# A change to a kernel

A Trainium2 kernel in raw Bass. Each change is traced through the code before it is run; then its result is given, and at the end why.

## The inputs

From the reference program:

~~~python
kernel_name = 'mk_hybrid_d1_jaxref_r8_02cb15'
~~~

The reference program's inputs, by name, type and shape:

~~~text
L0_attn_a_x: float32 [2, 1024, 256]
L0_attn_a_w_qkv: float32 [256, 288]
L0_attn_a_b_qkv: float32 [288]
L0_attn_a_w_fc: float32 [256, 256]
L0_attn_a_b_fc: float32 [256]
L0_attn_b_Wq: float32 [256, 256]
L0_attn_b_Wk: float32 [256, 256]
L0_attn_b_Wv: float32 [256, 256]
L0_attn_b_Wo: float32 [256, 256]
L0_ffn_w12: float32 [8, 256, 256]
L0_ffn_w3: float32 [8, 256, 128]
L0_ffn_router_w: float32 [8, 256]
L0_ffn_expert_bias: float32 [8]
L0_ffn_sw1: float32 [1024, 256]
L0_ffn_sw2: float32 [1024, 256]
L0_ffn_sw3: float32 [256, 1024]
~~~

## The kernel

This version passes the check below. Parts that the changes do not touch are left out, as marked.

~~~python
from contextlib import ExitStack
import numpy as np
import concourse.bass as bass
from concourse import mybir
F32 = mybir.dt.float32
F32R = mybir.dt.float32r
BF16 = mybir.dt.bfloat16
U16 = mybir.dt.uint16
U32 = mybir.dt.uint32
ACT = mybir.ActivationFunctionType
ALU = mybir.AluOpType
AX = mybir.AxisListType
NB, N, E = 2, 1024, 256
H, D = 16, 16
P = 128
T = NB * N
TT = T // P
CH = 512
NCH = T // CH
TC = CH // P
KE = E // P
G = H // 4
STEPS = NB * G
QT = N // P
HALF = QT // 2
NEXP = 8
UNITS = 16
FS = UNITS * NCH
EPS = 1e-5
NEG = -1e30
ROWS = 96
ALIBI = 6
PRODUCTS = [(0, 0), (1, 0), (2, 0), (0, 1), (1, 1), (0, 2)]
RUNS = [(0, 3), (3, 5), (5, 6)]
SBANKS = 3
KM_BANKS = (0, 1, 2)
SU_BANKS = (3, 6, 7)
# ... lines 38 to 46 left out
SU = score_units()
NSU = len(SU) + 1
QUADS = [(kt, part) for kt in range(QT) for part in range(kt // HALF, 2)]
PIECES = 4 * len(QUADS)
LAST_QUAD = (QUADS.index((HALF - 1, 0)), QUADS.index((QT - 1, 1)))
# ... lines 52 to 74 left out
FC_BEHIND = {20 + 7 * t: t for t in range(4)}
PV_LAG = 2
PV_BEHIND = 1
INVERT_AT, DIVIDE_AT = (2, 20), (19, 33)
QKV = [[("kv", 0), ("q", 0), ("q", 1)],
       [("q", 0), ("q", 1), ("k", 0), ("k", 1), ("v", 0), ("v", 1)]]
SPLIT = [3, 4]
def qkv_index(l, c, m):
    return (l and NCH * len(QKV[0])) + len(QKV[l]) * c + m
def split_index(l, c, m):
    return (l and NCH * SPLIT[0]) + SPLIT[l] * c + m
def turns(l, s):
    return (l and len(range(s % SBANKS, STEPS, SBANKS))), s // SBANKS + 1
def wait(eng, sem, count):
    if not isinstance(count, int) or count > 0:
        eng.wait_ge(sem, count)
def split_product(pe, out, terms):
    for n, (lh, ll, rh, rl) in enumerate(terms):
        pe.matmul(out, lh, rh, start=n == 0, stop=False)
        pe.matmul(out, ll, rh, start=False, stop=False)
        last = pe.matmul(out, lh, rl, start=False, stop=n == len(terms) - 1)
    return last
def program(nc, x, w_a, b_a, fc_a, w_b, fc_b, w_units, router, ebias, iota, consts, slopes, krows, out):
# ... lines 98 to 100 left out
    w_b_v = w_b.rearrange("(k p) m -> p k m", p=P)
    router_v = router.rearrange("(k p) m -> p k m", p=P)
    q_parts = [nc.dram_tensor(f"q_parts{l}", (NB, 3, D, H, N), BF16).ap() for l in range(2)]
    inverses = nc.dram_tensor("inverses", (2 * STEPS, 2, 4, CH), F32).ap()
    k_parts = [nc.dram_tensor(f"k_parts{l}", (NB, 3, D, (1, H)[l], N), BF16).ap() for l in range(2)]
    with ExitStack() as ctx:
        def sb(name, shape, dt):
            return ctx.enter_context(nc.sbuf_tensor(name, shape, dt))
        def sem(name):
            return ctx.enter_context(nc.semaphore(name))
# ... lines 111 to 121 left out
        bias_a = sb("bias_a", [P, 3], F32)
        wraw = sb("wraw", [P, KE, 768], F32)
# ... lines 124 to 126 left out
        vp = sb("vp", [P, TT, H, 32], F32)
# ... lines 128 to 142 left out
        ctx.enter_context(nc.sbuf_tensor("arena", [P, base[-1] - nc.sbuf_base], mybir.dt.uint8))
        def region(r, plan):
            at, found = base[r], []
            for name, shape, dt in plan:
                found.append(nc.alloc_sbuf_tensor_at(name, shape, dt, offset=at))
                at += int(np.prod(shape[1:])) * (2 if dt == BF16 else 4)
            assert at <= base[r] + size[r], (name, at - base[r])
            return found
        (pt,) = region(0, [("pt", [P, 2, 4, N], F32)])
        xt_h, xt_l = region(0, [(f"xt_{n}", [P, KE, T], F32R) for n in "hl"])
        (ot,) = region(1, [("ot", [P, G, T], F32)])
        yb, yr, hml, sg8, sc, sel, eq0, eq1, top, idx, idf, ssum = region(1, [
            ("yb", [P, 2, CH], F32), ("yr", [P, 2, CH], F32), ("hml", [P, 2, 3, CH], BF16),
            ("sg8", [NEXP, NCH, CH], F32), ("sc", [P, TT, NEXP], F32), ("sel", [P, TT, NEXP], F32),
            ("eq0", [P, TT, NEXP], F32), ("eq1", [P, TT, NEXP], F32), ("top", [P, TT, 8], F32),
            ("idx", [P, TT, 8], U32), ("idf", [P, TT, 2], F32), ("ssum", [P, 2, TT], F32)])
        qs, ks = region(2, [(f"{n}s", [P, SBANKS, 4, N], BF16) for n in "qk"])
        wr, = region(2, [("wr", [P, 2, 768], F32)])
        wu_h, wu_l = (nc.alloc_sbuf_tensor_at(f"wu_{n}", [P, 2, 768], F32R, offset=base[2] + (6 + 6 * m) * kb)
# ... lines 162 to 166 left out
        st_ps = [ctx.enter_context(nc.psum_tensor(f"st_ps{n}", [P, N], F32)) for n in range(2)]
        o_ps = ctx.enter_context(nc.psum_tensor("o_ps", [P, N], F32))
        su_ps = [ctx.enter_context(nc.psum_tensor(f"su_ps{n}", [P, CH], F32)) for n in range(2)]
        bank = [st_ps[0][:, 0:CH], st_ps[0][:, CH:N], st_ps[1][:, 0:CH], st_ps[1][:, CH:N],
                o_ps[:, 0:CH], o_ps[:, CH:N], su_ps[0][:, :], su_ps[1][:, :]]
        x_in = [sem(f"x_in{c}") for c in range(NCH)]
        const_in, wraw_in, wfc_in, unit_in = sem("const_in"), sem("wraw_in"), sem("wfc_in"), [sem("unit_in0"), sem("unit_in1")]
        const_ready, w_split, unit_split, ones_set = sem("const_ready"), sem("w_split"), sem("unit_split"), sem("ones_set")
        ln_stats, ln_aggr, ln_var, ln_rstd, xn_done = (sem(n) for n in ("ln_stats", "ln_aggr", "ln_var", "ln_rstd", "xn_done"))
        tr_done, xth_done, xtl_done = sem("tr_done"), sem("xth_done"), sem("xtl_done")
        qkv_done, evac_done, vt_done, vc_done = sem("qkv_done"), sem("evac_done"), sem("vt_done"), sem("vc_done")
        part_step, parts_done, parts_out = sem("part_step"), sem("parts_done"), [sem("parts_out0"), sem("parts_out1")]
        stk_in = [sem(f"stk_in{n}") for n in range(SBANKS)]
        max_in = [sem(f"max_in{n}") for n in range(SBANKS)]
        keys_in = [sem("keys_in0"), sem("keys_in1")]
        su_ready, su_used, mc_done, nm_step, nm_done = (sem(n) for n in ("su_ready", "su_used", "mc_done", "nm_step", "nm_done"))
        st_ready, p_ready, pv_done, ou_done, inv_done, ot_done = (
            sem(n) for n in ("st_ready", "p_ready", "pv_done", "ou_done", "inv_done", "ot_done"))
# ... lines 185 to 191 left out
        def step_no(l, s):
            return STEPS * l + s
        def stk_count(l, s):
            before, own = turns(l, s)
            return 16 * (len(RUNS) * before + (len(RUNS), 2 * len(RUNS) + 1)[l] * own)
        def max_count(l, s):
            before, own = turns(l, s)
            return 16 * 3 * (before + own)
        def batch_parts_out(l, b):
            return 16 * split_index(l, NCH // NB * (b + 1), 0) // 2
        block = ctx.enter_context(nc.Block())
        @block.sync
        def _(sp):
            for c in range(NCH):
                sp.dma_start(xs[:, TC * c:TC * c + TC, :], x_v[:, TC * c:TC * c + TC, :]).then_inc(x_in[c], 16)
                if c == 0:
                    sp.dma_start(cst[:, :, :], consts).then_inc(const_in, 16)
                    sp.dma_start(wraw[:, :, 0:3 * P], w_a_v).then_inc(wraw_in, 16)
            sp.dma_start(bias_a[:, :], b_a).then_inc(const_in, 16)
            sp.dma_start(ebb[:, :], ebias.partition_broadcast(P)).then_inc(const_in, 16)
            sp.dma_start(iota8[:, :], iota).then_inc(const_in, 16)
            sp.dma_start(wfc[:, :, :], fc_a).then_inc(wfc_in, 16)
            sp.wait_ge(w_split, 2)
            sp.dma_start(wraw[:, :, 0:P], router_v).then_inc(wraw_in, 16)
            sp.wait_ge(w_split, 4)
            sp.dma_start(wraw[:, :, :], w_b_v).then_inc(wraw_in, 16)
            def send_parts(l, c):
                for m in range(SPLIT[l]):
                    kind, mt = QKV[l][m]
                    n = split_index(l, c, m)
                    sp.wait_ge(parts_done, n + 1)
                    parts = q_parts if kind == "q" else k_parts
                    b, late = divmod(c, NCH // NB)
                    dst = parts[l][b].rearrange("t d h n -> (d h) t n")
                    rows = D if kind == "kv" else P
                    sp.dma_start(dst[rows * mt:rows * mt + rows, :, CH * late:CH * late + CH],
                                 hml[0:rows, n % 2, :, :]).then_inc(parts_out[n % 2], 16)
            def load_stack(l, s):
                b, g = divmod(s, G)
                r = s % SBANKS
                if s >= SBANKS:
                    sp.wait_ge(st_ready, PIECES * (step_no(l, s - SBANKS) + 1))
                for first, end in RUNS:
                    for stack, parts in ((qs, q_parts), (ks, k_parts))[:1 + l]:
                        if parts is q_parts:
                            src = parts[l][b, 0:end - first, :, 4 * g:4 * g + 4, :]
                        else:
                            pk = PRODUCTS[first][1]
                            src = parts[l][b, pk:pk + 1, :, 4 * g:4 * g + 4, :].to_broadcast([end - first, D, 4, N])
                        sp.dma_start(stack[D * first:D * end, r, :, :], src).then_inc(stk_in[r], 16)
                if l:
                    sp.dma_start(qs[ROWS:ROWS + ALIBI, r, :, :].bitcast(U16),
                                 slopes[:, 4 * g:4 * g + 4, :]).then_inc(stk_in[r], 16)
# ... lines 245 to 269 left out
            def attention(l):
                if l:
                    sp.wait_ge(added, TC * FS)
                    load_key_rows()
                for c in range(NCH - 1):
                    send_parts(l, c)
                for b in range(NB):
                    for n in range(2):
                        sp.wait_ge(parts_out[n], batch_parts_out(l, b))
                    if l == 0:
                        load_keys(b)
                    if b == 0:
                        load_stack(l, 0)
                        send_parts(l, NCH - 1)
                        for s in range(1, SBANKS):
                            load_stack(l, s)
                send_maxima(l, 0)
                for s in range(STEPS):
                    S = step_no(l, s)
                    if s:
                        spread_inverses(S - 1, 0)
                        gather_sums(S - 1, 1)
                    if s >= 1 and s + 2 < STEPS:
                        load_stack(l, s + 2)
                    if s:
                        spread_inverses(S - 1, 1)
                    gather_sums(S, 0)
                    if s + 1 < STEPS:
                        send_maxima(l, s + 1)
                S = step_no(l, STEPS - 1)
                spread_inverses(S, 0)
                gather_sums(S, 1)
                spread_inverses(S, 1)
                if l == 0:
                    sp.wait_ge(fc_done, TT // 2)
                    sp.dma_start(wfc[:, :, :], fc_b).then_inc(wfc_in, 16)
            def experts(f):
                sp.wait_ge(st_ready, PIECES * STEPS * (f + 1))
                for u in range(2):
                    sp.dma_start(wr[:, u, :], w_units[u]).then_inc(unit_in[u], 16)
                with sp.Fori(1, UNITS // 2) as i:
                    for u in range(2):
                        sp.wait_ge(unit_split, 2 * (UNITS * f) + 4 * i + 2 * u - 2)
                        sp.dma_start(wr[:, u, :], w_units[2 * i + u]).then_inc(unit_in[u], 16)
            attention(0)
# ... lines 315 to 317 left out
            for c in range(NCH):
                sp.wait_ge(added, TC * (2 * FS - NCH + c + 1))
                sp.dma_start(out_v[:, TC * c:TC * c + TC, :], xs[:, TC * c:TC * c + TC, :]).then_inc(out_sent, 16)
            sp.wait_ge(out_sent, 16 * NCH)
        @block.gpsimd
        def _(pool):
            pool.memset(mhalf[:, :], -0.5).then_inc(ones_set, 1)
            pool.memset(zero[:, :], 0.0).then_inc(ones_set, 1)
            def rstds(p):
                for c in range(NCH):
                    t = slice(TC * c, TC * c + TC)
                    pool.wait_ge(ln_aggr, TT * p + TC * (c + 1))
                    pool.tensor_scalar(ve[:, t], mv[:, t, 1], EPS, None, ALU.add).then_inc(ln_var, 1)
                    pool.wait_ge(ln_var, NCH * p + c + 1)
                    pool.tensor_tensor(rstd[:, t], ve[:, t], mhalf[:, :], ALU.pow).then_inc(ln_rstd, 1)
            def split_weights(n, hi, lo, m):
                pool.wait_ge(wraw_in, 16 * (n + 1))
                pool.tensor_copy(hi, wraw[:, :, 0:m]).then_inc(w_split, 1)
                pool.wait_ge(w_split, 2 * n + 1)
                pool.tensor_tensor(lo, wraw[:, :, 0:m], hi.bitcast(F32), ALU.subtract).then_inc(w_split, 1)
            def split_unit(f, u, i):
                n = UNITS * f + 2 * i + u
                pool.wait_ge(unit_in[u], 16 * (UNITS // 2 * f + i + 1))
                if not isinstance(i, int):
                    pool.wait_ge(down_done, 4 * n - 4)
                pool.tensor_tensor(wu_h[:, u, :], wr[:, u, :], zero[:, :].to_broadcast([P, 768]), ALU.subtract).then_inc(unit_split, 1)
                pool.wait_ge(unit_split, 2 * n + 1)
                pool.tensor_tensor(wu_l[:, u, :], wr[:, u, :], wu_h[:, u, :].bitcast(F32), ALU.subtract).then_inc(unit_split, 1)
            def experts(f):
                for u in range(2):
                    split_unit(f, u, 0)
                with pool.Fori(1, UNITS // 2) as i:
                    for u in range(2):
                        split_unit(f, u, i)
            pool.wait_ge(ones_set, 4)
            split_weights(0, wp_h[:, :, 0:3 * P], wp_l[:, :, 0:3 * P], 3 * P)
            rstds(0)
            split_weights(1, rt_h[:, :, :], rt_l[:, :, :], P)
            pool.wait_ge(qkv_done, NCH * len(QKV[0]))
            split_weights(2, wp_h[:, :, :], wp_l[:, :, :], 768)
            rstds(1)
            experts(0)
            rstds(2)
            rstds(3)
            experts(1)
        @block.tensor
        def _(pe):
            def transpose_chunk(p, c):
                pe.wait_ge(xn_done, TT * p + TC * (c + 1))
                for k in range(KE):
                    n = KE * (NCH * p + c) + k
                    wait(pe, xtl_done, n - 3)
                    for t in range(TC):
                        last = pe.transpose(bank[n % 4][:, P * t:P * t + P], xn[:, c % 2, t, P * k:P * k + P], ident)
                    last.then_inc(tr_done, 1)
            def qkv(l):
                pe.wait_ge(w_split, 2 + 4 * l)
                if l:
                    pe.wait_ge(added, TC * FS)
                for c in range(NCH):
                    pe.wait_ge(xtl_done, KE * (NCH * 2 * l + c + 1))
                    tok = slice(CH * c, CH * c + CH)
                    for m, (kind, mt) in enumerate(QKV[l]):
                        n = qkv_index(l, c, m)
                        out_b = bank[4 + n % 4]
                        wait(pe, evac_done, n - 3)
                        if l == 0 and (n - 4) >= 0 and (n - 4) % 3 == 0:
                            pe.wait_ge(vc_done, (n - 4) // 3 + 1)
                        if kind == "v":
                            for t in range(2):
                                tt = TC * c + 2 * mt + t
                                ts = slice(P * tt, P * tt + P)
                                last = split_product(pe, out_b[:, E * t:E * t + E], [
                                    (xt_h[:, k, ts], xt_l[:, k, ts], wp_h[:, k, 2 * E:], wp_l[:, k, 2 * E:]) for k in range(KE)])
                        else:
                            col = P * (m if l == 0 else {"q": 0, "k": 2}[kind] + mt)
                            last = split_product(pe, out_b, [
                                (wp_h[:, k, col:col + P], wp_l[:, k, col:col + P], xt_h[:, k, tok], xt_l[:, k, tok])
                                for k in range(KE)])
                        last.then_inc(qkv_done, 1)
                    if l == 0:
                        n = qkv_index(l, c, 0)
                        pe.wait_ge(evac_done, n + 1)
                        for t in range(TC):
                            last = pe.transpose(bank[4 + n % 4][:, 32 * t:32 * t + 32],
                                                yb[0:32, split_index(l, c, 0) % 2, P * t:P * t + P], ident[0:32, 0:32])
                        last.then_inc(vt_done, 1)
            def key_stack(l, s):
                return (lambda j: ks[:, s // G, 0, :]) if l == 0 else (lambda j: ks[:, s % SBANKS, j, :])
            def query_major(l, s, u):
                qt, half, j0, share, width, diagonal = SU[u]
                n = NSU * step_no(l, s) + u
                if u == 0:
                    pe.wait_ge(stk_in[s % SBANKS], stk_count(l, s))
                    if l == 0 and s == G:
                        pe.wait_ge(keys_in[1], 16 * (len(RUNS) + 1))
                out_b = bank[SU_BANKS[n % len(SU_BANKS)]]
                wait(pe, su_used, n - len(SU_BANKS) + 1)
                rows = ROWS + l * ALIBI
                for a in range(share):
# ... lines 418 to 421 left out
                    if diagonal:
                        last = pe.matmul(out_b[:, c0 + width - P:c0 + width], identb, mask_q, start=False, stop=True)
                last.then_inc(su_ready, 1)
            def transpose_maxima(l, s):
                S = step_no(l, s)
                n = NSU * S + NSU - 1
                pe.wait_ge(mc_done, S + 1)
                pe.wait_ge(su_used, n - len(SU_BANKS) + 1)
                pe.transpose(bank[SU_BANKS[n % len(SU_BANKS)]][0:32, 0:P], mc[:, S % 2, :, :].rearrange("p j t -> p (j t)"), ident).then_inc(su_ready, 1)
            def key_major(l, s, q, j):
                n = PIECES * step_no(l, s) + 4 * q + j
                if q == 0 and j == 0:
                    pe.wait_ge(max_in[s % SBANKS], max_count(l, s))
                wait(pe, p_ready, n - len(KM_BANKS) + 1)
                rows = ROWS + l * ALIBI + 3
                kt, part = QUADS[q]
# ... lines 438 to 441 left out
                if diagonal:
                    last = pe.matmul(bank[KM_BANKS[n % len(KM_BANKS)]][:, lo - CH * part:lo - CH * part + P], identb, mask_k, start=False, stop=True)
                last.then_inc(st_ready, 1)
            def values(l, s, q):
                S = step_no(l, s)
# ... lines 447 to 457 left out
            def attention(l):
                pe.wait_ge(evac_done, qkv_index(l, NCH - 1, len(QKV[l]) - 1) + 1)
                if l == 0:
                    pe.wait_ge(vc_done, NCH)
                pe.wait_ge(keys_in[0], 16 * (len(RUNS) + 1 + l))
                for u in range(NSU - 1):
                    query_major(l, 0, u)
                transpose_maxima(l, 0)
                for ahead, u in UNITS_BEFORE:
                    query_major(l, ahead, u)
                for n in range(PIECES * STEPS):
                    s, piece = divmod(n, PIECES)
                    q, j = divmod(piece, 4)
                    key_major(l, s, q, j)
                    if j == PV_BEHIND and n // 4 >= PV_LAG:
                        values(l, *divmod(n // 4 - PV_LAG, len(QUADS)))
                    for ahead, u in UNITS_BEHIND[n]:
                        if u < len(SU):
                            query_major(l, ahead, u)
                        else:
                            transpose_maxima(l, ahead)
                    if s == STEPS - 1 and piece in FC_BEHIND:
                        output_projection(l, FC_BEHIND[piece])
                for q in range(len(QUADS) - PV_LAG, len(QUADS)):
                    values(l, STEPS - 1, q)
# ... lines 483 to 496 left out
            def route(f, c):
                if c == 0:
                    pe.wait_ge(w_split, 4)
                if c == 2:
                    pe.wait_ge(fc_added, TT // 2 * (f + 1))
                pe.wait_ge(xtl_done, KE * (NCH * (2 * f + 1) + c + 1))
                tok = slice(CH * c, CH * c + CH)
                split_product(pe, bank[4 + c], [(rt_h[:, k, :], rt_l[:, k, :], xt_h[:, k, tok], xt_l[:, k, tok])
                                                for k in range(KE)]).then_inc(rt_done, 1)
# ... lines 506 to 510 left out
            def between(l):
                p = 2 * l + 1
                for tt in range(len(FC_BEHIND), QT):
                    output_projection(l, tt)
                transpose_chunk(p, 0)
                transpose_chunk(p, 1)
                for tt in range(QT, TT):
                    output_projection(l, tt)
                transpose_chunk(p, 2)
                route(l, 0)
                route(l, 1)
                transpose_chunk(p, 3)
                route(l, 2)
                route(l, 3)
                for c in range(NCH):
                    transpose_scores(l, c)
            def up(f, i, e):
# ... lines 528 to 530 left out
                if c == 0:
                    pe.wait_ge(unit_split, 2 * (UNITS * f + 2 * i + u + 1))
                wait(pe, h_done, s - 1)
                for a, ready in enumerate((g_ready, u_ready)):
                    split_product(pe, bank[2 * (e % 2) + a], [
                        (wu_h[:, u, E * a + P * k:E * a + P * k + P], wu_l[:, u, E * a + P * k:E * a + P * k + P],
                         xt_h[:, k, tok], xt_l[:, k, tok]) for k in range(KE)]).then_inc(ready, 1)
            def down(f, i, e):
                s = FS * f + 8 * i + e
                u, c = divmod(e, NCH)
                pe.wait_ge(hl_done, s + 1)
                wait(pe, added, TC * (s - 1))
                for t in range(TC):
                    ts = slice(P * t, P * t + P)
                    last = split_product(pe, bank[4 + 2 * (e % 2) + t // 2][:, E * (t % 2):E * (t % 2) + E], [
                        (hh[:, e % 2, ts], hl[:, e % 2, ts], wu_h[:, u, 2 * E:], wu_l[:, u, 2 * E:])])
                last.then_inc(down_done, 1)
            def experts(f):
                for e in range(8):
                    up(f, 0, e)
                    if e == 0:
                        pe.wait_ge(rt_used, NCH * (f + 1))
                    else:
                        down(f, 0, e - 1)
                with pe.Fori(1, UNITS // 2) as i:
                    for e in range(8):
                        up(f, i, e)
                        if e:
                            down(f, i, e - 1)
                        else:
                            down(f, i - 1, 7)
                down(f, UNITS // 2 - 1, 7)
            pe.wait_ge(const_ready, 3)
            pe.wait_ge(ones_set, 4)
            for l in range(2):
                for c in range(NCH):
                    transpose_chunk(2 * l, c)
                qkv(l)
                attention(l)
                between(l)
                experts(l)
        @block.scalar
        def _(act):
            def x_hi(p):
                for n in range(KE * NCH * p, KE * NCH * (p + 1)):
                    c, k = divmod(n % (KE * NCH), KE)
                    act.wait_ge(tr_done, n + 1)
                    act.copy(xt_h[:, k, CH * c:CH * c + CH], bank[n % 4]).then_inc(xth_done, 1)
            def qkv(l):
                for c in range(NCH):
                    for m, (kind, mt) in enumerate(QKV[l]):
                        n = qkv_index(l, c, m)
                        act.wait_ge(qkv_done, n + 1)
                        src = bank[4 + n % 4]
                        if kind == "v":
                            tt = TC * c + 2 * mt
                            act.copy(vp[:, tt:tt + 2, :, 0:D], src.rearrange("p (t h d) -> p t h d", t=2, d=D)).then_inc(evac_done, 1)
                            continue
                        y = split_index(l, c, m)
                        wait(act, parts_done, y - 1)
                        if l == 0 and m == 2:
                            act.wait_ge(vt_done, c + 1)
                        if l == 0:
                            act.activation(yb[:, y % 2, :], src, ACT.Identity, bias=bias_a[:, m:m + 1]).then_inc(evac_done, 1)
                        else:
                            act.copy(yb[:, y % 2, :], src).then_inc(evac_done, 1)
            def attention(l):
                def take_output(S, part):
                    act.wait_ge(pv_done, len(QUADS) * S + 1 + LAST_QUAD[part])
                    wait(act, ot_done, 2 * S + part - 1)
                    act.copy(ou[:, CH * part:CH * part + CH], o_ps[:, CH * part:CH * part + CH]).then_inc(ou_done, 1)
                for s in range(STEPS):
                    S = step_no(l, s)
                    for n in range(PIECES):
                        q, j = divmod(n, 4)
                        kt, part = QUADS[q]
                        lo, hi = queries(q)
                        i = PIECES * S + n
                        act.wait_ge(st_ready, i + 1)
                        if last_quad(S, q) is not None:
                            act.wait_ge(pv_done, last_quad(S, q) + 1)
                        act.activation(pt[:, kt % 2, j, lo:hi], bank[KM_BANKS[i % len(KM_BANKS)]][:, lo - CH * part:hi - CH * part], ACT.Exp,
                                       scale=1 / np.sqrt(D)).then_inc(p_ready, 1)
                        if s and n == 4 * PV_LAG - 1:
                            take_output(S - 1, 1)
                        if n == 4 * (LAST_QUAD[0] + PV_LAG + 1) - 1:
                            take_output(S, 0)
                take_output(step_no(l, STEPS - 1), 1)
            def route(f):
                for c in range(NCH):
                    act.wait_ge(rt_done, NCH * f + c + 1)
                    act.activation(sg8[:, c, :], bank[4 + c][0:NEXP, :], ACT.Sigmoid).then_inc(sig_done, 1)
            def hidden(f, i, e):
                s = FS * f + 8 * i + e
                act.wait_ge(g_ready, s + 1)
                wait(act, h_done, s - 1)
                act.activation(sg[:, e % 2, :], bank[2 * (e % 2)], ACT.Silu).then_inc(silu_done, 1)
                act.wait_ge(h_done, s + 1)
                wait(act, down_done, s - 1)
                act.copy(hh[:, e % 2, :], hf[:, e % 2, :]).then_inc(hh_done, 1)
            def experts(f):
                for e in range(8):
                    hidden(f, 0, e)
                with act.Fori(1, UNITS // 2) as i:
                    for e in range(8):
                        hidden(f, i, e)
            act.wait_ge(const_in, 64)
            act.copy(cstb[:, :, :], cst[:, 0:3, :]).then_inc(const_ready, 1)
            act.wait_ge(const_ready, 1)
            act.copy(mc[:, 0, 0, 0:1], cst[:, 0, 0:1]).then_inc(const_ready, 2)
            for l in range(2):
                x_hi(2 * l)
                qkv(l)
                attention(l)
                x_hi(2 * l + 1)
                route(l)
                experts(l)
        @block.vector
        def _(dve):
            def stats(p, c):
                if p == 0:
                    dve.wait_ge(x_in[c], 16)
                elif p % 2:
                    dve.wait_ge(fc_added, TT // 2 * (p // 2) + 2 * (c + 1))
                else:
                    dve.wait_ge(added, TC * (FS * (p // 2) - NCH + c + 1))
                for t in range(TC * c, TC * c + TC):
                    dve.bn_stats(st[:, t, :], xs[:, t, :]).then_inc(ln_stats, 1)
                for t in range(TC * c, TC * c + TC):
                    dve.wait_ge(ln_stats, TT * p + t + 1)
                    dve.bn_aggr(mv[:, t, :], st[:, t, :]).then_inc(ln_aggr, 1)
            def normalise(p, c):
                dve.wait_ge(ln_rstd, NCH * p + c + 1)
                wait(dve, tr_done, KE * (NCH * p + c - 1))
                for t in range(TC):
                    tt = TC * c + t
                    dve.tensor_scalar(xn[:, c % 2, t, :], xs[:, tt, :], mv[:, tt, 0:1], rstd[:, tt:tt + 1],
                                      ALU.subtract, ALU.mult).then_inc(xn_done, 1)
            def lows(p, c):
                for k in range(KE):
                    n = KE * (NCH * p + c) + k
                    dve.wait_ge(xth_done, n + 1)
                    dve.tensor_tensor(xt_l[:, k, CH * c:CH * c + CH], bank[n % 4],
                                      xt_h[:, k, CH * c:CH * c + CH].bitcast(F32), ALU.subtract).then_inc(xtl_done, 1)
            def layernorm(p):
                stats(p, 0)
                for c in range(NCH):
                    if c + 1 < NCH:
                        stats(p, c + 1)
                    normalise(p, c)
                    if c:
                        lows(p, c - 1)
                lows(p, NCH - 1)
            def split(l, c, m):
                y = split_index(l, c, m)
                a = y % 2
                dve.wait_ge(evac_done, qkv_index(l, c, m) + 1)
                wait(dve, parts_out[a], 16 * (y // 2))
                dve.tensor_copy(hml[:, a, 0, :], yb[:, a, :]).then_inc(part_step, 1)
                dve.wait_ge(part_step, 3 * y + 1)
                dve.tensor_tensor(yr[:, a, :], yb[:, a, :], hml[:, a, 0, :], ALU.subtract).then_inc(part_step, 1)
                dve.wait_ge(part_step, 3 * y + 2)
                dve.tensor_copy(hml[:, a, 1, :], yr[:, a, :]).then_inc(part_step, 1)
                dve.wait_ge(part_step, 3 * y + 3)
                dve.tensor_tensor(hml[:, a, 2, :], yr[:, a, :], hml[:, a, 1, :], ALU.subtract).then_inc(parts_done, 1)
            def qkv(l):
                for c in range(NCH):
                    for m in range(SPLIT[l]):
                        split(l, c, m)
                    if l == 0:
                        n = qkv_index(l, c, 0)
                        dve.wait_ge(vt_done, c + 1)
                        dve.tensor_copy(vp[:, TC * c:TC * c + TC, 0, 0:D],
                                        bank[4 + n % 4][:, 0:32 * TC].rearrange("p (t m) -> p t m", m=32)[:, :, D:32]).then_inc(vc_done, 1)
            def maximum(l, s, u):
                qt, half, j0, share, width, _ = SU[u]
                S = step_no(l, s)
                n = NSU * S + u
                dve.wait_ge(su_ready, n + 1)
                if qt < HALF:
# ... lines 711 to 715 left out
            def maxima_parts(l, s):
                S = step_no(l, s)
# ... lines 718 to 722 left out
                src = bank[SU_BANKS[n % len(SU_BANKS)]][0:32, 0:P]
                dve.tensor_scalar(nmx[:, a, 0, :], src, -1.0, None, ALU.mult).then_inc(nm_step, 1)
                dve.wait_ge(nm_step, 2 * S + 1)
                dve.scalar_tensor_tensor(nmr[:, :], src, -1.0, nmx[:, a, 0, :], ALU.mult, ALU.subtract).then_inc(su_used, 1)
                dve.wait_ge(su_used, n + 1)
                dve.tensor_copy(nmx[:, a, 1, :], nmr[:, :]).then_inc(nm_step, 1)
                dve.wait_ge(nm_step, 2 * S + 2)
                dve.tensor_tensor(nmx[:, a, 2, :], nmr[:, :], nmx[:, a, 1, :], ALU.subtract).then_inc(nm_done, 1)
            def invert(S, part):
                dve.wait_ge(sums_in, 16 * (2 * S + part + 1))
# ... lines 733 to 739 left out
            def attention(l):
                for u in range(NSU - 1):
                    maximum(l, 0, u)
                maxima_parts(l, 0)
                for s in range(STEPS):
                    if s + 1 < STEPS:
                        for u in range(NSU - 1):
                            for part in range(2):
                                if s and u == INVERT_AT[part]:
                                    invert(step_no(l, s - 1), part)
                                if s and u == DIVIDE_AT[part]:
                                    divide(l, s - 1, part)
                            maximum(l, s + 1, u)
                        maxima_parts(l, s + 1)
                for part in range(2):
                    invert(step_no(l, STEPS - 2), part)
                    divide(l, STEPS - 2, part)
# ... lines 757 to 761 left out
            def between(l):
                p = 2 * l + 1
                add_projection(l, 0)
                invert(step_no(l, STEPS - 1), 0)
                add_projection(l, 1)
                divide(l, STEPS - 1, 0)
                stats(p, 0)
                normalise(p, 0)
                add_projection(l, 2)
                add_projection(l, 3)
                stats(p, 1)
                normalise(p, 1)
                lows(p, 0)
                lows(p, 1)
                invert(step_no(l, STEPS - 1), 1)
                add_projection(l, 4)
                add_projection(l, 5)
                divide(l, STEPS - 1, 1)
                stats(p, 2)
                normalise(p, 2)
                add_projection(l, 6)
                add_projection(l, 7)
                stats(p, 3)
                normalise(p, 3)
                lows(p, 2)
                lows(p, 3)
                for c in range(NCH):
                    dve.wait_ge(rtt_done, NCH * l + c + 1)
                    dve.tensor_copy(sc[:, TC * c:TC * c + TC, :], bank[4 + c][:, 0:TC * NEXP].rearrange("p (t e) -> p t e", e=NEXP)).then_inc(rt_used, 1)
            def route(f, stage):
                def shape(ap):
                    return ap.unsqueeze(2).to_broadcast([P, TT, NEXP])
                iota_b = iota8[:, :].unsqueeze(1).to_broadcast([P, TT, NEXP])
                done = f * (2 * TT + 8)
                if stage == 0:
                    dve.wait_ge(rt_used, NCH * (f + 1))
                    dve.tensor_tensor(sel[:, :, :], sc[:, :, :], ebb[:, :].unsqueeze(1).to_broadcast([P, TT, NEXP]), ALU.add).then_inc(rt_step, 1)
                if stage in (1, 2):
                    dve.wait_ge(rt_step, done + 1)
                    for t in range(TT // 2 * (stage - 1), TT // 2 * stage):
                        dve.max(top[:, t, :], sel[:, t, :]).then_inc(rt_step, 1)
                if stage in (3, 4):
                    dve.wait_ge(rt_step, done + 1 + TT)
                    for t in range(TT // 2 * (stage - 3), TT // 2 * (stage - 2)):
                        dve.max_index(idx[:, t, :], top[:, t, :], sel[:, t, :]).then_inc(rt_step, 1)
                if stage == 5:
                    dve.wait_ge(rt_step, done + 1 + 2 * TT)
                    dve.tensor_copy(idf[:, :, :], idx[:, :, 0:2]).then_inc(rt_step, 1)
                    dve.wait_ge(rt_step, done + 2 + 2 * TT)
                    dve.tensor_tensor(eq0[:, :, :], iota_b, shape(idf[:, :, 0]), ALU.is_equal).then_inc(rt_step, 1)
                    dve.tensor_tensor(eq1[:, :, :], iota_b, shape(idf[:, :, 1]), ALU.is_equal).then_inc(rt_step, 1)
                if stage == 6:
                    dve.wait_ge(rt_step, done + 4 + 2 * TT)
                    dve.tensor_tensor(eq0[:, :, :], eq0[:, :, :], eq1[:, :, :], ALU.add).then_inc(rt_step, 1)
                    dve.wait_ge(rt_step, done + 5 + 2 * TT)
                    dve.tensor_tensor(eq1[:, :, :], eq0[:, :, :], sc[:, :, :], ALU.mult).then_inc(rt_step, 1)
                    dve.wait_ge(rt_step, done + 6 + 2 * TT)
                    dve.tensor_reduce(ssum[:, 0, :], eq1[:, :, :], AX.X, ALU.add).then_inc(rt_step, 1)
                if stage == 7:
                    dve.wait_ge(rt_step, done + 7 + 2 * TT)
                    dve.tensor_scalar(ssum[:, 1, :], ssum[:, 0, :], 1e-9, None, ALU.add).then_inc(rt_step, 1)
                    dve.wait_ge(rt_step, done + 8 + 2 * TT)
                    dve.reciprocal(ssum[:, 0, :], ssum[:, 1, :]).then_inc(comb_done, 1)
                    dve.wait_ge(comb_done, 2 * f + 1)
                    dve.tensor_tensor(comb[:, :, NEXP:UNITS], eq1[:, :, :], shape(ssum[:, 0, :]), ALU.mult).then_inc(comb_done, 1)
            def hidden(f, i, e):
                s = FS * f + 8 * i + e
                a = e % 2
                dve.wait_ge(silu_done, s + 1)
                dve.wait_ge(u_ready, s + 1)
                wait(dve, hl_done, s - 1)
                dve.tensor_tensor(hf[:, a, :], bank[2 * a + 1], sg[:, a, :], ALU.mult).then_inc(h_done, 1)
                dve.wait_ge(hh_done, s + 1)
                dve.tensor_tensor(hl[:, a, :], hf[:, a, :], hh[:, a, :].bitcast(F32), ALU.subtract).then_inc(hl_done, 1)
            def add(f, i, e):
                s = FS * f + 8 * i + e
                u, c = divmod(e, NCH)
                dve.wait_ge(down_done, s + 1)
                wait(dve, added, TC * (s - NCH + 1))
                for t in range(TC):
                    tt = TC * c + t
                    col = 2 * i + u
                    dve.scalar_tensor_tensor(xs[:, tt, :], bank[4 + 2 * (e % 2) + t // 2][:, E * (t % 2):E * (t % 2) + E],
                                             comb[:, tt, bass.ds(col, 1)], xs[:, tt, :], ALU.mult, ALU.add).then_inc(added, 1)
            def experts(f):
                for e in range(8):
                    hidden(f, 0, e)
                    if e:
                        add(f, 0, e - 1)
                    route(f, e)
                with dve.Fori(1, UNITS // 2) as i:
                    for e in range(8):
                        hidden(f, i, e)
                        if e:
                            add(f, i, e - 1)
                        else:
                            add(f, i - 1, 7)
                add(f, UNITS // 2 - 1, 7)
            dve.memset(vp[:, :, :, :], 1.0).then_inc(ones_set, 1)
            dve.memset(comb[:, :, :], 1.0).then_inc(ones_set, 1)
            dve.wait_ge(const_in, 64)
            for l in range(2):
                layernorm(2 * l)
                qkv(l)
                attention(l)
                between(l)
                experts(l)
def parts_of(a):
    found = []
# ... lines 871 to 891 left out
def kernel(**inputs):
# ... lines 893 to 900 left out
    b_a = np.concatenate([b_qkv[E:], b_qkv[:P - 2 * D], by_dim(b_qkv[:E])]).reshape(3, P).T
    def padded_fc(w, bias=None):
        a = np.zeros((4, 32, G, E), w.dtype)
        a[:, :D] = w.reshape(G, 4, D, E).transpose(1, 2, 0, 3)
# ... lines 905 to 927 left out
    args = [nc.dram_tensor(k, v.shape, mybir.dt.from_np(v.dtype), kind="ExternalInput").ap() for k, v in arrays.items()]
    args.append(nc.dram_tensor("out_dram", (NB, N, E), F32, kind="ExternalOutput").ap())
# ... lines 930 to 933 left out
~~~

## The check

Each version is built for the chip and then run in the instruction-level simulator with its race detector on. The run must end, and the outputs must be finite and agree with the reference within bounds. A version can fail by a data race, a semaphore race, a deadlock, NaN or inf, wrong values, a read of memory that it has not written, or a refusal by the build. The simulator fills memory that was never written with NaN and refuses most reads of bytes that still belong to an earlier tile. The race detector takes semaphore waits and drains, with what follows from them, as order. Queue order serves between TensorE's matmuls and transposes, except in the row-tile case below; on another engine it does not order a compute instruction's write after an earlier compute instruction's read, whatever the distance. It also counts as data races, when nothing orders them, two engines on one PSUM bank and 32-partition quadrant, reads included; two matmuls from different row tiles of one tiling mode into one bank and quadrant; and two Pool instructions in which different Q7 cores both read or both write the same 16 partitions, the cores being counted from each operand's start partition. A wait on an engine's compute instruction covers its earlier compute instructions. Most reads of SBUF or PSUM bytes last written under another tensor's name are refused, padding included.

## Change 1, to the kernel above

~~~diff
--- before.py
+++ after.py
@@ -79,6 +79,7 @@
 QKV = [[("kv", 0), ("q", 0), ("q", 1)],
        [("q", 0), ("q", 1), ("k", 0), ("k", 1), ("v", 0), ("v", 1)]]
 SPLIT = [3, 4]
+PBUFS = 6
 def qkv_index(l, c, m):
     return (l and NCH * len(QKV[0])) + len(QKV[l]) * c + m
 def split_index(l, c, m):
@@ -151,8 +152,8 @@
         (pt,) = region(0, [("pt", [P, 2, 4, N], F32)])
         xt_h, xt_l = region(0, [(f"xt_{n}", [P, KE, T], F32R) for n in "hl"])
         (ot,) = region(1, [("ot", [P, G, T], F32)])
-        yb, yr, hml, sg8, sc, sel, eq0, eq1, top, idx, idf, ssum = region(1, [
-            ("yb", [P, 2, CH], F32), ("yr", [P, 2, CH], F32), ("hml", [P, 2, 3, CH], BF16),
+        yb, yr, hml = region(1, [("yb", [P, 2, CH], F32), ("yr", [P, 2, CH], F32), ("hml", [P, PBUFS, 3, CH], BF16)])
+        sg8, sc, sel, eq0, eq1, top, idx, idf, ssum = region(1, [
             ("sg8", [NEXP, NCH, CH], F32), ("sc", [P, TT, NEXP], F32), ("sel", [P, TT, NEXP], F32),
             ("eq0", [P, TT, NEXP], F32), ("eq1", [P, TT, NEXP], F32), ("top", [P, TT, 8], F32),
             ("idx", [P, TT, 8], U32), ("idf", [P, TT, 2], F32), ("ssum", [P, 2, TT], F32)])
@@ -175,7 +176,8 @@
         ln_stats, ln_aggr, ln_var, ln_rstd, xn_done = (sem(n) for n in ("ln_stats", "ln_aggr", "ln_var", "ln_rstd", "xn_done"))
         tr_done, xth_done, xtl_done = sem("tr_done"), sem("xth_done"), sem("xtl_done")
         qkv_done, evac_done, vt_done, vc_done = sem("qkv_done"), sem("evac_done"), sem("vt_done"), sem("vc_done")
-        part_step, parts_done, parts_out = sem("part_step"), sem("parts_done"), [sem("parts_out0"), sem("parts_out1")]
+        high_done, rest_done, mid_done, parts_done = (sem(n) for n in ("high_done", "rest_done", "mid_done", "parts_done"))
+        parts_out = [sem(f"parts_out{n}") for n in range(PBUFS)]
         stk_in = [sem(f"stk_in{n}") for n in range(SBANKS)]
         max_in = [sem(f"max_in{n}") for n in range(SBANKS)]
         keys_in = [sem("keys_in0"), sem("keys_in1")]
@@ -197,8 +199,8 @@
         def max_count(l, s):
             before, own = turns(l, s)
             return 16 * 3 * (before + own)
-        def batch_parts_out(l, b):
-            return 16 * split_index(l, NCH // NB * (b + 1), 0) // 2
+        def batch_parts_out(l, b, n):
+            return 16 * len(range(n, split_index(l, NCH // NB * (b + 1), 0), PBUFS))
         block = ctx.enter_context(nc.Block())
         @block.sync
         def _(sp):
@@ -213,8 +215,6 @@
             sp.dma_start(wfc[:, :, :], fc_a).then_inc(wfc_in, 16)
             sp.wait_ge(w_split, 2)
             sp.dma_start(wraw[:, :, 0:P], router_v).then_inc(wraw_in, 16)
-            sp.wait_ge(w_split, 4)
-            sp.dma_start(wraw[:, :, :], w_b_v).then_inc(wraw_in, 16)
             def send_parts(l, c):
                 for m in range(SPLIT[l]):
                     kind, mt = QKV[l][m]
@@ -225,7 +225,7 @@
                     dst = parts[l][b].rearrange("t d h n -> (d h) t n")
                     rows = D if kind == "kv" else P
                     sp.dma_start(dst[rows * mt:rows * mt + rows, :, CH * late:CH * late + CH],
-                                 hml[0:rows, n % 2, :, :]).then_inc(parts_out[n % 2], 16)
+                                 hml[0:rows, n % PBUFS, :, :]).then_inc(parts_out[n % PBUFS], 16)
             def load_stack(l, s):
                 b, g = divmod(s, G)
                 r = s % SBANKS
@@ -274,8 +274,8 @@
                 for c in range(NCH - 1):
                     send_parts(l, c)
                 for b in range(NB):
-                    for n in range(2):
-                        sp.wait_ge(parts_out[n], batch_parts_out(l, b))
+                    for n in range(PBUFS):
+                        sp.wait_ge(parts_out[n], batch_parts_out(l, b, n))
                     if l == 0:
                         load_keys(b)
                     if b == 0:
@@ -283,6 +283,9 @@
                         send_parts(l, NCH - 1)
                         for s in range(1, SBANKS):
                             load_stack(l, s)
+                if l == 0:
+                    sp.wait_ge(w_split, 4)
+                    sp.dma_start(wraw[:, :, :], w_b_v).then_inc(wraw_in, 16)
                 send_maxima(l, 0)
                 for s in range(STEPS):
                     S = step_no(l, s)
@@ -330,6 +333,10 @@
                     pool.tensor_scalar(ve[:, t], mv[:, t, 1], EPS, None, ALU.add).then_inc(ln_var, 1)
                     pool.wait_ge(ln_var, NCH * p + c + 1)
                     pool.tensor_tensor(rstd[:, t], ve[:, t], mhalf[:, :], ALU.pow).then_inc(ln_rstd, 1)
+            def last_parts(l):
+                for y in range(split_index(l, 0, 0), split_index(l, NCH, 0)):
+                    pool.wait_ge(mid_done, y + 1)
+                    pool.tensor_tensor(hml[:, y % PBUFS, 2, :], yr[:, y % 2, :], hml[:, y % PBUFS, 1, :], ALU.subtract).then_inc(parts_done, 1)
             def split_weights(n, hi, lo, m):
                 pool.wait_ge(wraw_in, 16 * (n + 1))
                 pool.tensor_copy(hi, wraw[:, :, 0:m]).then_inc(w_split, 1)
@@ -352,12 +359,14 @@
             pool.wait_ge(ones_set, 4)
             split_weights(0, wp_h[:, :, 0:3 * P], wp_l[:, :, 0:3 * P], 3 * P)
             rstds(0)
+            last_parts(0)
             split_weights(1, rt_h[:, :, :], rt_l[:, :, :], P)
             pool.wait_ge(qkv_done, NCH * len(QKV[0]))
             split_weights(2, wp_h[:, :, :], wp_l[:, :, :], 768)
             rstds(1)
             experts(0)
             rstds(2)
+            last_parts(1)
             rstds(3)
             experts(1)
         @block.tensor
@@ -371,6 +380,8 @@
                         last = pe.transpose(bank[n % 4][:, P * t:P * t + P], xn[:, c % 2, t, P * k:P * k + P], ident)
                     last.then_inc(tr_done, 1)
             def qkv(l):
+                transpose_chunk(2 * l, 0)
+                transpose_chunk(2 * l, 1)
                 pe.wait_ge(w_split, 2 + 4 * l)
                 if l:
                     pe.wait_ge(added, TC * FS)
@@ -402,6 +413,8 @@
                             last = pe.transpose(bank[4 + n % 4][:, 32 * t:32 * t + 32],
                                                 yb[0:32, split_index(l, c, 0) % 2, P * t:P * t + P], ident[0:32, 0:32])
                         last.then_inc(vt_done, 1)
+                    if c + 2 < NCH:
+                        transpose_chunk(2 * l, c + 2)
             def key_stack(l, s):
                 return (lambda j: ks[:, s // G, 0, :]) if l == 0 else (lambda j: ks[:, s % SBANKS, j, :])
             def query_major(l, s, u):
@@ -563,20 +576,20 @@
             pe.wait_ge(const_ready, 3)
             pe.wait_ge(ones_set, 4)
             for l in range(2):
-                for c in range(NCH):
-                    transpose_chunk(2 * l, c)
                 qkv(l)
                 attention(l)
                 between(l)
                 experts(l)
         @block.scalar
         def _(act):
-            def x_hi(p):
-                for n in range(KE * NCH * p, KE * NCH * (p + 1)):
-                    c, k = divmod(n % (KE * NCH), KE)
+            def x_hi(p, c):
+                for k in range(KE):
+                    n = KE * (NCH * p + c) + k
                     act.wait_ge(tr_done, n + 1)
                     act.copy(xt_h[:, k, CH * c:CH * c + CH], bank[n % 4]).then_inc(xth_done, 1)
             def qkv(l):
+                x_hi(2 * l, 0)
+                x_hi(2 * l, 1)
                 for c in range(NCH):
                     for m, (kind, mt) in enumerate(QKV[l]):
                         n = qkv_index(l, c, m)
@@ -587,13 +600,15 @@
                             act.copy(vp[:, tt:tt + 2, :, 0:D], src.rearrange("p (t h d) -> p t h d", t=2, d=D)).then_inc(evac_done, 1)
                             continue
                         y = split_index(l, c, m)
-                        wait(act, parts_done, y - 1)
+                        bias = {"bias": bias_a[:, m:m + 1]} if l == 0 else {}
+                        wait(act, parts_out[y % PBUFS], 16 * (y // PBUFS))
+                        act.activation(hml[:, y % PBUFS, 0, :], src, ACT.Identity, **bias).then_inc(high_done, 1)
+                        wait(act, rest_done, y - 1)
                         if l == 0 and m == 2:
                             act.wait_ge(vt_done, c + 1)
-                        if l == 0:
-                            act.activation(yb[:, y % 2, :], src, ACT.Identity, bias=bias_a[:, m:m + 1]).then_inc(evac_done, 1)
-                        else:
-                            act.copy(yb[:, y % 2, :], src).then_inc(evac_done, 1)
+                        act.activation(yb[:, y % 2, :], src, ACT.Identity, **bias).then_inc(evac_done, 1)
+                    if c + 2 < NCH:
+                        x_hi(2 * l, c + 2)
             def attention(l):
                 def take_output(S, part):
                     act.wait_ge(pv_done, len(QUADS) * S + 1 + LAST_QUAD[part])
@@ -639,10 +654,10 @@
             act.wait_ge(const_ready, 1)
             act.copy(mc[:, 0, 0, 0:1], cst[:, 0, 0:1]).then_inc(const_ready, 2)
             for l in range(2):
-                x_hi(2 * l)
                 qkv(l)
                 attention(l)
-                x_hi(2 * l + 1)
+                for c in range(NCH):
+                    x_hi(2 * l + 1, c)
                 route(l)
                 experts(l)
         @block.vector
@@ -672,36 +687,41 @@
                     dve.wait_ge(xth_done, n + 1)
                     dve.tensor_tensor(xt_l[:, k, CH * c:CH * c + CH], bank[n % 4],
                                       xt_h[:, k, CH * c:CH * c + CH].bitcast(F32), ALU.subtract).then_inc(xtl_done, 1)
-            def layernorm(p):
-                stats(p, 0)
-                for c in range(NCH):
-                    if c + 1 < NCH:
-                        stats(p, c + 1)
-                    normalise(p, c)
-                    if c:
-                        lows(p, c - 1)
-                lows(p, NCH - 1)
             def split(l, c, m):
                 y = split_index(l, c, m)
-                a = y % 2
                 dve.wait_ge(evac_done, qkv_index(l, c, m) + 1)
-                wait(dve, parts_out[a], 16 * (y // 2))
-                dve.tensor_copy(hml[:, a, 0, :], yb[:, a, :]).then_inc(part_step, 1)
-                dve.wait_ge(part_step, 3 * y + 1)
-                dve.tensor_tensor(yr[:, a, :], yb[:, a, :], hml[:, a, 0, :], ALU.subtract).then_inc(part_step, 1)
-                dve.wait_ge(part_step, 3 * y + 2)
-                dve.tensor_copy(hml[:, a, 1, :], yr[:, a, :]).then_inc(part_step, 1)
-                dve.wait_ge(part_step, 3 * y + 3)
-                dve.tensor_tensor(hml[:, a, 2, :], yr[:, a, :], hml[:, a, 1, :], ALU.subtract).then_inc(parts_done, 1)
+                dve.wait_ge(high_done, y + 1)
+                wait(dve, parts_done, y - 1)
+                dve.tensor_tensor(yr[:, y % 2, :], yb[:, y % 2, :], hml[:, y % PBUFS, 0, :], ALU.subtract).then_inc(rest_done, 1)
+                dve.wait_ge(rest_done, y + 1)
+                dve.tensor_copy(hml[:, y % PBUFS, 1, :], yr[:, y % 2, :]).then_inc(mid_done, 1)
+            def split_chunk(l, c):
+                for m in range(SPLIT[l]):
+                    split(l, c, m)
+                if l == 0:
+                    n = qkv_index(l, c, 0)
+                    dve.wait_ge(vt_done, c + 1)
+                    dve.tensor_copy(vp[:, TC * c:TC * c + TC, 0, 0:D],
+                                    bank[4 + n % 4][:, 0:32 * TC].rearrange("p (t m) -> p t m", m=32)[:, :, D:32]).then_inc(vc_done, 1)
             def qkv(l):
-                for c in range(NCH):
-                    for m in range(SPLIT[l]):
-                        split(l, c, m)
-                    if l == 0:
-                        n = qkv_index(l, c, 0)
-                        dve.wait_ge(vt_done, c + 1)
-                        dve.tensor_copy(vp[:, TC * c:TC * c + TC, 0, 0:D],
-                                        bank[4 + n % 4][:, 0:32 * TC].rearrange("p (t m) -> p t m", m=32)[:, :, D:32]).then_inc(vc_done, 1)
+                p = 2 * l
+                if l == 0:
+                    stats(p, 0)
+                    stats(p, 1)
+                normalise(p, 0)
+                stats(p, 2)
+                normalise(p, 1)
+                lows(p, 0)
+                stats(p, 3)
+                lows(p, 1)
+                normalise(p, 2)
+                split_chunk(l, 0)
+                lows(p, 2)
+                normalise(p, 3)
+                split_chunk(l, 1)
+                lows(p, 3)
+                split_chunk(l, 2)
+                split_chunk(l, 3)
             def maximum(l, s, u):
                 qt, half, j0, share, width, _ = SU[u]
                 S = step_no(l, s)
@@ -849,19 +869,24 @@
                     if e:
                         add(f, 0, e - 1)
                     route(f, e)
-                with dve.Fori(1, UNITS // 2) as i:
+                last = UNITS // 2 - 1
+                with dve.Fori(1, last) as i:
                     for e in range(8):
                         hidden(f, i, e)
                         if e:
                             add(f, i, e - 1)
                         else:
                             add(f, i - 1, 7)
+                for e in range(8):
+                    hidden(f, last, e)
+                    add(f, last if e else last - 1, (e - 1) % 8)
+                    if f == 0 and e in (6, 7):
+                        stats(2, e - 6)
                 add(f, UNITS // 2 - 1, 7)
             dve.memset(vp[:, :, :, :], 1.0).then_inc(ones_set, 1)
             dve.memset(comb[:, :, :], 1.0).then_inc(ones_set, 1)
             dve.wait_ge(const_in, 64)
             for l in range(2):
-                layernorm(2 * l)
                 qkv(l)
                 attention(l)
                 between(l)
~~~

### Trace

1. The diff in order.
   - `PBUFS = 6`: the `hml` ring goes from 2 to 6 slots.
   - Region 1: `yb`, `yr`, `hml` form one plan, and `sg8`…`ssum` form a second plan from the same base.
   - Semaphores: `part_step` goes; `high_done`, `rest_done`, `mid_done` and six `parts_out` arrive.
   - `batch_parts_out` takes a slot.
   - SP: the `w_b_v` load into `wraw`, with its `w_split` 4 wait, moves into `attention(0)`; `send_parts` uses `n % PBUFS`.
   - Pool: `last_parts` writes `hml[..., 2, :]`.
   - PE: transposes are interleaved with `qkv`, two chunks ahead. ACT: `x_hi` per chunk, and a BF16 evacuation before the F32 one.
   - DVE: shorter `split`, new `qkv` order, last expert trip peeled, `stats(2, 0)` and `stats(2, 1)` placed inside it.

2. Space in region 1. `yb` 4096 + `yr` 4096 + `hml` 6·3·512·2 = 18432 gives 26624 bytes. `ot` in the same region takes 4·2048·4 = 32768, so the assert holds. In the second plan `sg8` takes 0..8192, and `sc` to `ssum` end at 11520, over `hml` slots 0 and 1. Net growth is seven semaphores; the printed lists stay far under 256.

3. Does the new overlay let layer 1 overwrite routing data still in use? ACT's first `hml` write in layer 1 (y = 12, slot 0) follows `qkv_done` 13. PE reaches that product only after `pe.wait_ge(added, TC * FS)`, 256, which is DVE's final add of experts 0, issued after every `route(0, stage)`. `sg8` was read by PE's own earlier transposes, and `rtt_done` follows them all. In the other direction, ACT writes `sg8` after `rt_done`, issued behind all output projections that read `ot`. Each tensor is rewritten under its own name before being read. Closed.

4. Can `divide` write `ot` while `hml` is still being sent? SP waits for all six `parts_out` at b = 1 before `send_maxima` and the sum gathers. Layer 0, b = 1: `len(range(n, 12, 6))` = 2, so 32 each. Layer 1: the total is 28, so slots 0..3 want 16·5 = 80 and slots 4, 5 want 64; 28 sends give exactly that. The bodies of `divide` and `gather_sums` are left out, but `invert` waits on `sums_in`, fed behind these waits.

5. Ring semaphores: can two DMAs on one `parts_out` mix their counts? The Trainium skill's DMA page warns that two transfers in flight on one semaphore make an intermediate wait unsafe. ACT waits `16 * (y // PBUFS)` before writing slot y % 6, and SP sends y only after `parts_done` y + 1, so y + 6 cannot start before y has landed. For y = 6, 16; y = 12, 32; y = 27 (slot 3), 64, after y = 3, 9, 15, 21. Closed.

6. Data path of `split`.
   - DVE waits `evac_done` and `high_done` y + 1, so `hml` part 0 and `yb` are written.
   - `yr[y % 2]` is rewritten after `parts_done` y − 1, Pool's read of y − 2; Pool had waited `mid_done` y − 1, so DVE's own copy out of that slot had completed too.
   - `mid_done` y + 1 precedes Pool's read of `hml` part 1 and `yr`.
   - DVE no longer waits on `parts_out` itself; it and Pool inherit it through `high_done`.
   - SP's `parts_done` carries ACT, DVE and Pool writes transitively.

   Pool's operands are all SBUF, hence legal.

7. `yb[y % 2]`: ACT now waits `rest_done` y − 1 instead of `parts_done`. The readers of y − 2 are DVE's subtraction, covered, and PE's transpose of the "kv" chunk y = 3c. Slot 3c % 2 is next written at y = 3c + 2, m = 2, which has `vt_done` c + 1. That wait stands before the `yb` write. The BF16 write before it touches only `hml`. PE's transpose into the product's bank waits `evac_done`, ACT's second read, covering its first. Both new activations read one bank on one engine.

8. Layer 0 deadlock check.
   - PE: T0, T1, Q0, V0, T2, Q1, V1, T3, Q2, V2, Q3, V3.
   - ACT: X0, X1, E0, X2, E1, X3, E2, E3.
   - DVE: S0, S1, N0, S2, N1, L0, S3, L1, N2, split0, L2, N3, split1, L3, split2, split3.

   N2 wants `tr_done` 2, from T0. Q0 wants `xtl_done` 2 (L0). E0 at y = 2 wants `rest_done` 1 (split0, past N2) and `vt_done` 1. Split y = 2 wants `parts_done` 1; Pool reaches `last_parts` after S3, already issued. Q1's n = 4 wants `vc_done` 1, the end of split0, which needs only Q0 and V0. T2 wants N2 and `xtl_done` 1, 2. T3 wants N3, before split1, and `xtl_done` 3, 4. L3 wants X3, behind E1, which split1 accompanies. No cycle.

9. Does SP block this? Its early waits are `w_split` 2, from Pool's first task. If `w_split` 4 had stayed early, Pool would reach it only after `last_parts(0)`, whose y = 6 needs a send; it now stands behind every layer 0 send. The `w_b_v` load still follows all router reads of `wraw`. Pool's `split_weights(2)` waits `wraw_in` 48 and `qkv_done` 12. E3 in layer 0 wants y = 3..5 sent, which precede the batch wait. Layer 1: y = 27 wants y = 21, of chunk 2, sent before the batch wait too. Bodies of `load_keys` and `load_key_rows` are left out.

10. Layer 1 order. Q0's six products use `evac_done` n − 3; ACT at y = 14 wants `rest_done` 13; DVE reaches split0 after L1 and N2, neither needing Q0. Split y = 14 wants `parts_done` 13, from Pool after `rstds(2)`, whose four aggregates come from S0..S3, all before split0. Transposes use banks 0..3, whose expert readers precede `xn_done` in DVE's chain; products on banks 4..7 keep the `added` wait.

11. Peeled loop. `Fori(1, 7)` runs i = 1..6. For `last` = 7: e = 0 adds (6, 7), e = 1..7 add (7, e − 1), and the final add is (7, 7); none is lost or repeated. At e = 6 the newest add is s = 61, `added` 248; `stats(2, 0)` waits 4·(64 − 4 + 1) = 244. At e = 7, 252 against 248. Chunks 0 and 1 are final by then. `mv` and `st` were last read for p = 1, before `xn_done`, which PE's chain back to DVE covers. `stats` order stays 0, 1, 2, 3, so the `ln_stats` counts hold.

12. Values: part 0 is the BF16 rounding of the same source (biased in layer 0), and `yb` the F32 form, so the three parts still sum to `yb`. Bank handover into attention: `evac_done`, `vc_done`, and Q3's `xtl_done` wait cover banks 0..7.

13. No fault is found. The riskiest new access is Pool's read of `yr[:, y % 2, :]` beside DVE's rewrite, closed by `wait(dve, parts_done, y - 1)`; next is the routing overlay, closed by `pe.wait_ge(added, TC * FS)`. The forecast is a pass, with the omitted bodies as residual risk.

Verdict before the run: it passes the check (chance of passing: 88 in 100).

### Result

The version passed the check.

## Why change 1 passed

A near version deadlocked:

~~~text
DeadlockException: Deadlock detected!
simulate(): machine quiescent with 23 timeline(s) still parked — deadlock:
  core 0 I-1054: parked on SemWait { wait: SyncWait { sync_type: semaphore, id: 122, ant_name: Some("evac_done"), wait_mode: sem_ge_imm, wait_value: Some(7), wait_reg: None }, receive_overhead_ns: 29 }
  core 0 I-10685: parked on SemWait { wait: SyncWait { sync_type: semaphore, id: 122, ant_name: Some("evac_done"), wait_mode: sem_ge_imm, wait_value: Some(7), wait_reg: None }, receive_overhead_ns: 11 }
[cut]
~~~

From that version to this one:

~~~diff
--- before.py
+++ after.py
@@ -216,6 +216,4 @@
             sp.wait_ge(w_split, 2)
             sp.dma_start(wraw[:, :, 0:P], router_v).then_inc(wraw_in, 16)
-            sp.wait_ge(w_split, 4)
-            sp.dma_start(wraw[:, :, :], w_b_v).then_inc(wraw_in, 16)
             def send_parts(l, c):
                 for m in range(SPLIT[l]):
@@ -286,4 +284,7 @@
                         for s in range(1, SBANKS):
                             load_stack(l, s)
+                if l == 0:
+                    sp.wait_ge(w_split, 4)
+                    sp.dma_start(wraw[:, :, :], w_b_v).then_inc(wraw_in, 16)
                 send_maxima(l, 0)
                 for s in range(STEPS):
~~~

It could most easily have broken on SP. ACT may write slot 0 again at y = 6 only after `wait(act, parts_out[y % PBUFS], 16 * (y // PBUFS))`, that is 16 from SP's send of y = 0.

In the near version SP stood before its first send at `sp.wait_ge(w_split, 4)`. Pool's first `split_weights` gives 2; increments 3 and 4 come from `split_weights(1, ...)`, queued behind `last_parts(0)`, which waits for `mid_done` up to 12. Without a send ACT stops at y = 6, Pool at `mid_done` 7, and SP never moves: a cycle of SP, Pool, DVE (which gives `mid_done`) and ACT.

The message fits. In layer 0, y equals the product index n, so six evacuations finish and `evac_done` stays at 6. Both instructions shown want 7. The message does not name their engines: likely DVE in `split` at y = 6 and PE before its transposes of chunk 2, where n + 1 = 7.

This version puts the wait and the `w_b_v` load after all twelve layer 0 sends, before `send_maxima(l, 0)`. Pool's need for that load comes later still, in `split_weights(2, ...)`. The deciding order is in the code, given that an engine parked on a wait issues nothing queued behind it. The message shows the stall.

The trace in hindsight. The forecast was right. Step 9 decided it: "whose y = 6 needs a send" names the cycle that stopped the near version, although step 13 ranks the `yr` rewrite and the overlay as riskier.

Step 2 is false in "Net growth is seven semaphores". The removed line made four (`part_step`, `parts_done`, two `parts_out`) and the added lines make ten (`high_done`, `rest_done`, `mid_done`, `parts_done`, six `parts_out`), so growth is six. The conclusion stands.

Step 3 leans on the left-out `transpose_scores`, step 4 on `divide` and `gather_sums`, step 9 on `load_keys` and `load_key_rows`. The pass settles those doubts for the simulator; a chip run is not run.

To carry over. When work is moved onto an engine ahead of an increment that another engine awaits, check whether that work needs, through a buffer ring, something the waiting engine issues only after its wait; trace the first reuse of a slot, here y = 6.
